# A change to a kernel

A Trainium2 kernel in Tile for eight cores. Each change is traced through the code before it is run; then its result is given, and at the end why.

## The inputs

From the reference program:

~~~python
kernel_name = 'mk_xattn_ffn_d2_seqx_r4_c0152f'
~~~

The reference program's inputs, by name, type and shape, before any split over the cores:

~~~text
x: bfloat16 [32, 128, 1024]
ctx_4096: bfloat16 [32, 128, 1024]
L0_xattn_Wq: bfloat16 [64, 128]
L0_xattn_bq: bfloat16 [64]
L0_xattn_Wk: bfloat16 [64, 128]
L0_xattn_bk: bfloat16 [64]
L0_xattn_Wv: bfloat16 [128, 128]
L0_xattn_bv: bfloat16 [128]
L0_ffn_weight: bfloat16 [1024, 1024]
L0_ffn_bias: bfloat16 [1024]
L0_ffn_gate_w: bfloat16 [8, 1024]
L0_ffn_in_channel_scale: bfloat16 [8, 1024]
L0_ffn_out_channel_scale: bfloat16 [8, 1024]
L1_xattn_Wq: bfloat16 [1024, 1024]
L1_xattn_bq: bfloat16 [1024]
L1_xattn_Wk: bfloat16 [1024, 1024]
L1_xattn_bk: bfloat16 [1024]
L1_ffn_A: bfloat16 [8, 16, 1024]
L1_ffn_B: bfloat16 [8, 1024, 16]
L1_ffn_Wr: bfloat16 [8, 1024]
L1_ffn_br: bfloat16 [8]
~~~

## The kernel

This version passes the check below.

~~~python
import concourse.bass as bass
import concourse.tile as tile
from concourse import mybir
from concourse.masks import make_identity
BF = mybir.dt.bfloat16
F32 = mybir.dt.float32
ALU = mybir.AluOpType
ACT = mybir.ActivationFunctionType
AX = mybir.AxisListType
PSUM = bass.MemoryType.PSUM
CORES = ("core_a", "core_b", "hbm")
NB = 4
GROUPS = [list(range(8))]
SHIFT = 50.0
def input_shard_spec():
    return {
        "x": (CORES, None, None),
        "ctx_4096": (CORES, None, None),
        "L0_ffn_weight": (CORES, None),
        "L0_ffn_gate_w": (None, CORES),
        "L1_xattn_Wk": (None, CORES),
        "L1_ffn_A": (None, None, CORES),
        "L1_ffn_B": (None, CORES, None),
        "L1_ffn_Wr": (None, CORES),
    }
def kernel(tc, ins, outs):
    nc = tc.nc
    out = outs[0]
    V, S, G, T = nc.vector, nc.scalar, nc.gpsimd, nc.tensor
    with (
        tc.sbuf_pool(name="const", bufs=1) as cp,
        tc.sbuf_pool(name="work", bufs=2) as wp,
        tc.tile_pool(name="psb", bufs=2, space=PSUM) as pb,
        tc.tile_pool(name="psa", bufs=2, space=PSUM) as pa,
        tc.tile_pool(name="pst", bufs=2, space=PSUM) as pt,
    ):
        def big():
            return pb.tile([128, 1024], F32, name="big", tag="big")
        def acc(n):
            return pa.tile([128, n], F32, name="acc", tag="acc")
        def trp(shape):
            return pt.tile(shape, BF, name="trp", tag="trp")
        ident = cp.tile([128, 128], BF, name="ident")
        make_identity(nc, ident[:])
        mhalf = cp.tile([128, 1], F32, name="mhalf")
        G.memset(mhalf[:], -0.5)
        wqk0 = cp.tile([64, 260], BF, name="wqk0")
        x_sb, c_sb = [], []
        for b in range(NB):
            x_sb.append(cp.tile([128, 1024], BF, name=f"x{b}"))
            c_sb.append(cp.tile([128, 1024], BF, name=f"c{b}"))
        nc.sync.dma_start(out=c_sb[0][:], in_=ins["ctx_4096"][0, :, :])
        nc.scalar.dma_start(out=wqk0[:, 130:258], in_=ins["L0_xattn_Wk"][:, :])
        nc.sync.dma_start(out=wqk0[:, 0:128], in_=ins["L0_xattn_Wq"][:, :])
        nc.scalar.dma_start(out=x_sb[0][:], in_=ins["x"][0, :, :])
        nc.sync.dma_start(out=wqk0[:, 128:129], in_=ins["L0_xattn_bq"][:].rearrange("(p o) -> p o", o=1))
        wv = cp.tile([128, 128], BF, name="wv")
        nc.sync.dma_start(out=wv[:], in_=ins["L0_xattn_Wv"][:, :])
        wsh = wp.tile([128, 1024], BF, name="osb", tag="osb")
        nc.sync.dma_start(out=wsh[:], in_=ins["L0_ffn_weight"][:, :])
        wk1 = cp.tile([128, 8, 128], BF, name="wk1")
        nc.sync.dma_start(out=wk1[:], in_=ins["L1_xattn_Wk"][:, :].rearrange("(d p) y -> p d y", p=128))
        nc.sync.dma_start(out=c_sb[1][:], in_=ins["ctx_4096"][1, :, :])
        nc.sync.dma_start(out=x_sb[1][:], in_=ins["x"][1, :, :])
        wq1 = wp.tile([128, 8, 1024], BF, name="P", tag="P", bufs=3)
        for h in range(2):
            nc.sync.dma_start(
                out=wq1[:, h * 4:(h + 1) * 4, :],
                in_=ins["L1_xattn_Wq"][h * 512:(h + 1) * 512, :].rearrange("(d p) x -> p d x", p=128),
            )
        for b in range(2, NB):
            nc.sync.dma_start(out=c_sb[b][:], in_=ins["ctx_4096"][b, :, :])
            nc.sync.dma_start(out=x_sb[b][:], in_=ins["x"][b, :, :])
        ash = cp.tile([128, 128], BF, name="ash")
        nc.gpsimd.dma_start(out=ash[:], in_=ins["L1_ffn_A"][:, :, :].rearrange("h r d -> (h r) d"))
        bsh = cp.tile([128, 8, 16], BF, name="bsh")
        nc.gpsimd.dma_start(out=bsh[:], in_=ins["L1_ffn_B"][:, :, :].rearrange("h o r -> o h r"))
        gws = cp.tile([128, 128], BF, name="gws")
        V.memset(gws[:], 0.0)
        nc.gpsimd.dma_start(out=gws[0:8, :], in_=ins["L1_ffn_Wr"][:, :])
        nc.gpsimd.dma_start(out=gws[8:16, :], in_=ins["L0_ffn_gate_w"][:, :])
        bq8 = cp.tile([128, 128], BF, name="bq8")
        V.memset(bq8[:], 0.0)
        nc.gpsimd.dma_start(out=bq8[0:8, :], in_=ins["L1_xattn_bq"][:].rearrange("(a p) -> a p", p=128))
        bv = cp.tile([128, 1], BF, name="bv")
        nc.gpsimd.dma_start(out=bv[:], in_=ins["L0_xattn_bv"][:].rearrange("(p o) -> p o", o=1))
        ics = cp.tile([128, 1024], BF, name="ics")
        ocs = cp.tile([128, 1024], BF, name="ocs")
        V.memset(ics[:], 0.0)
        V.memset(ocs[:], 0.0)
        nc.gpsimd.dma_start(out=ics[0:8, :], in_=ins["L0_ffn_in_channel_scale"][:, :])
        nc.gpsimd.dma_start(out=ocs[0:8, :], in_=ins["L0_ffn_out_channel_scale"][:, :])
        fbias = cp.tile([128, 1024], BF, name="fbias")
        nc.gpsimd.dma_start(
            out=fbias[:],
            in_=ins["L0_ffn_bias"][:].rearrange("(o n) -> o n", o=1).broadcast_to([128, 1024]))
        br = cp.tile([128, 8], BF, name="br")
        nc.gpsimd.dma_start(
            out=br[:], in_=ins["L1_ffn_br"][:].rearrange("(o n) -> o n", o=1).broadcast_to([128, 8]))
        ps = acc(129)
        T.matmul(ps[:, 0:128], wqk0[:, 0:128], wqk0[:, 130:258], start=True, stop=True)
        T.matmul(ps[:, 128:129], wqk0[:, 130:258], wqk0[:, 128:129], start=True, stop=True)
        a0 = cp.tile([128, 128], BF, name="a0")
        V.tensor_copy(a0[:], ps[:, 0:128])
        w0 = cp.tile([128, 1], F32, name="w0")
        V.tensor_copy(w0[:], ps[:, 128:129])
        nshift = cp.tile([128, 1], F32, name="nshift")
        V.memset(nshift[:], -SHIFT)
        tp = trp([128, 128])
        T.transpose(tp[:], wv[:], ident[:])
        wvt = cp.tile([128, 128], BF, name="wvt")
        V.tensor_copy(wvt[:], tp[:])
        def rstd(var, scale):
            ve = wp.tile([128, 2], F32, name="ve", tag="ve", bufs=4)
            G.tensor_scalar(ve[:, 0:1], var, scale, 1e-5, op0=ALU.mult, op1=ALU.add)
            G.tensor_tensor(ve[:, 1:2], ve[:, 0:1], mhalf[:], ALU.pow)
            return ve[:, 1:2]
        def ln_apply(src, mean, rs):
            o = wp.tile([128, 1024], BF, name="lnx", tag="lnx", bufs=3)
            V.tensor_scalar(o[:], src[:], mean, rs, op0=ALU.subtract, op1=ALU.mult)
            return o
        def ln_full(src):
            st = wp.tile([128, 2, 6], F32, name="st", tag="st", bufs=4)
            V.bn_stats(st[:, 0, :], src[:, 0:512])
            V.bn_stats(st[:, 1, :], src[:, 512:1024])
            mv = wp.tile([128, 2], F32, name="mv", tag="mv", bufs=4)
            V.bn_aggr(mv[:], st[:])
            return ln_apply(src, mv[:, 0:1], rstd(mv[:, 1:2], 1.0))
        def ln_sum(src, ssum):
            m = wp.tile([128, 3], F32, name="mm", tag="mm", bufs=4)
            V.tensor_scalar(m[:, 0:1], ssum, 1.0 / 1024.0, None, op0=ALU.mult)
            V.tensor_scalar(m[:, 1:2], ssum, -1.0 / 1024.0, None, op0=ALU.mult)
            sq = wp.tile([128, 1024], BF, name="sq", tag="sq", bufs=1)
            S.activation(sq[:], src[:], ACT.Square, bias=m[:, 1:2], accum_out=m[:, 2:3])
            return ln_apply(src, m[:, 0:1], rstd(m[:, 2:3], 1.0 / 1024.0))
        W1 = 1296
        W2 = 1026
        pay1 = cp.tile([128, W1], BF, name="pay1")
        all1 = cp.tile([128, 8, W1], BF, name="all1")
        pay2 = cp.tile([128, W2], BF, name="pay2")
        all2 = cp.tile([128, 8, W2], BF, name="all2")
        bqc = cp.tile([128, 8], BF, name="bqc")
        def shard_w():
            tp = trp([128, 8, 128])
            for h in range(8):
                T.transpose(tp[:, h, :], wsh[:, h * 128:(h + 1) * 128], ident[:])
            S.activation(pay1[:, 0:1024], tp[:].rearrange("p a b -> p (a b)"), ACT.Sign)
            tp = trp([128, 4, 128])
            T.transpose(tp[:, 0, :], ash[:], ident[:])
            T.transpose(tp[:, 1, :], gws[:], ident[:])
            T.transpose(tp[:, 2, :], bsh[:].rearrange("o h r -> o (h r)"), ident[:])
            T.transpose(tp[:, 3, :], bq8[:], ident[:])
            V.tensor_copy(pay1[:, 1024:1168], tp[:, 0:2, :].rearrange("p a b -> p (a b)")[:, 0:144])
            V.tensor_copy(pay1[:, 1168:1296], tp[:, 2, :])
            V.tensor_copy(bqc[:], tp[:, 3, 0:8])
        def m_half(h):
            mp = acc(512)
            for d in range(8):
                T.matmul(mp[:], wk1[:, d, :], wq1[:, d, h * 512:(h + 1) * 512], start=(d == 0), stop=(d == 7))
            V.tensor_copy(pay2[:, h * 512:(h + 1) * 512], mp[:])
        def m_rest():
            up = acc(1)
            for d in range(8):
                T.matmul(up[:], wk1[:, d, :], bqc[:, d:d + 1], start=(d == 0), stop=(d == 7))
            V.memset(pay2[:, 1024:1026], 0.0)
            V.tensor_copy(pay2[:, 1024:1025], up[:])
            with tc.collective(replica_groups=GROUPS, shared_outs=[all1[:], all2[:]], sems=2) as cc:
                n1 = cc.remote_dma_broadcast_einops(all1[:], pay1[:], remote_sem=cc.sems[0], repeat="R p f -> S p R f")
                n2 = cc.remote_dma_broadcast_einops(all2[:], pay2[:], remote_sem=cc.sems[1], repeat="R p f -> S p R f")
                cc.wait_inc(cc.sems[0], n1, acquire=[all1[:]])
                cc.wait_inc(cc.sems[1], n2, acquire=[all2[:]])
        ct = cp.tile([128, 8, 512], BF, name="ct")
        vsb = []
        for i in range(2):
            v_ = cp.tile([128, 8, 129], BF, name=f"v{i}")
            G.memset(v_[:, :, 128:129], 1.0)
            vsb.append(v_)
        hs, Ps, x1s, ons, ops, xls = {}, {}, {}, {}, {}, {}
        def a_h(b):
            c = c_sb[b]
            gp = big()
            for h in range(2):
                T.matmul(gp[:, h * 512:(h + 1) * 512], a0[:], c[:, h * 512:(h + 1) * 512], start=True, stop=True)
            hs[b] = wp.tile([128, 1024], BF, name="h", tag="h")
            V.tensor_scalar(hs[b][:], gp[:], w0[:], None, op0=ALU.add)
            Ps[b] = wp.tile([128, 8, 1024], BF, name="P", tag="P", bufs=3)
        def a_ln(b):
            xls[b] = ln_full(x_sb[b])
        def a_v(b):
            vp = big()
            for s in range(8):
                T.matmul(vp[:, s * 128:(s + 1) * 128], xls[b][:, s * 128:(s + 1) * 128], wvt[:], start=True, stop=True)
            V.tensor_copy(vsb[b % 2][:, :, 0:128], vp[:].rearrange("p (a b) -> p a b", b=128))
        def a_r(b, s):
            rp = big()
            for h in range(2):
                T.matmul(rp[:, h * 512:(h + 1) * 512], c_sb[b][:, s * 128:(s + 1) * 128],
                         hs[b][:, h * 512:(h + 1) * 512], start=True, stop=True)
            S.activation(Ps[b][:, s, :], rp[:], ACT.Exp, bias=nshift[:])
        def a_pv(b, j):
            if j == 0:
                ons[b] = wp.tile([128, 8, 128], BF, name="on", tag="on")
            if j % 3 == 0:
                ops[b] = pa.tile([128, 3, 129], F32, name="acc", tag="acc")
            op = ops[b]
            for s in range(8):
                T.matmul(op[:, j % 3, :], Ps[b][:, s, j * 128:(j + 1) * 128], vsb[b % 2][:, s, :],
                         start=(s == 0), stop=(s == 7))
            if j % 3 == 2 or j == 7:
                n = j % 3 + 1
                j0 = j - n + 1
                rd = wp.tile([128, 3, 1], F32, name="rd", tag="rd", bufs=4)
                V.reciprocal(rd[:, 0:n, :], op[:, 0:n, 128:129])
                V.tensor_tensor(ons[b][:, j0:j0 + n, :], op[:, 0:n, 0:128],
                                rd[:, 0:n, :].broadcast_to([128, n, 128]), ALU.mult)
        def a_fin(b):
            tp = trp([128, 1024])
            for j in range(8):
                T.transpose(tp[:, j * 128:(j + 1) * 128], ons[b][:, j, :], ident[:])
            x1 = wp.tile([128, 1024], BF, name="x1", tag="x1", bufs=4)
            ss = wp.tile([128, 1], F32, name="ss1", tag="ss1", bufs=4)
            V.scalar_tensor_tensor(x1[:], tp[:], bv[:], x_sb[b][:], op0=ALU.add, op1=ALU.add, accum_out=ss[:])
            x1s[b] = (x1, ss)
        def a_ct(b):
            tp = trp([128, 8, 128])
            for j in range(8):
                T.transpose(tp[:, j, :], c_sb[b][:, j * 128:(j + 1) * 128], ident[:])
            V.tensor_copy(ct[:, :, b * 128:(b + 1) * 128], tp[:])
        ht = cp.tile([128, 8, 512], BF, name="ht")
        def a_H(xb):
            hp = acc(512)
            for y in range(8):
                T.matmul(hp[:], all2[:, y, xb * 128:(xb + 1) * 128], ct[:, y, :], start=(y == 0), stop=(y == 7))
            S.copy(ht[:, xb, :], hp[:])
        a_h(0)
        a_ln(0)
        for s in range(3):
            a_r(0, s)
        shard_w()
        a_r(0, 3)
        a_v(0)
        a_r(0, 4)
        a_h(1)
        a_ln(1)
        for s in range(5, 8):
            a_r(0, s)
        m_half(0)
        m_half(1)
        m_rest()
        for b in range(1, NB):
            for s in range(8):
                a_r(b, s)
                a_pv(b - 1, s)
                if s == 1:
                    a_v(b)
                if s == 3 and b + 1 < NB:
                    a_h(b + 1)
                    a_ln(b + 1)
                if s == 5:
                    a_ct(b - 1)
            a_fin(b - 1)
        a_ct(3)
        a_H(0)
        for j in range(8):
            a_pv(3, j)
            if j % 2 == 1 and j < 7:
                a_H(j // 2 + 1)
        a_fin(3)
        for xb in range(4, 8):
            a_H(xb)
        cup = pa.tile([128, 512], F32, name="acc", tag="acc")
        upad = wp.tile([128, 8, 128], BF, name="xs", tag="xs")
        G.memset(upad[:], 0.0)
        V.tensor_copy(upad[:, :, 0:1], all2[:, :, 1024:1025])
        for y in range(8):
            T.matmul(cup[:], upad[:, y, :], ct[:, y, :], start=(y == 0), stop=(y == 7))
        cu = cp.tile([128, 512], BF, name="cu")
        V.tensor_copy(cu[:], cup[:])
        one0 = cp.tile([128, 128], BF, name="one0")
        G.memset(one0[:], 0.0)
        G.memset(one0[0:1, :], 1.0)
        rpads = []
        for i in range(2):
            r_ = cp.tile([128, 128], BF, name=f"rpad{i}")
            G.memset(r_[:], 0.0)
            rpads.append(r_)
        def transpose_tok(src, tag):
            tp = trp([128, 8, 128])
            for j in range(8):
                T.transpose(tp[:, j, :], src[:, j * 128:(j + 1) * 128], ident[:])
            o = wp.tile([128, 8, 128], BF, name="xT", tag="xT", bufs=4)
            S.copy(o[:], tp[:])
            return o
        def softmax8(lg, width, scale, tag):
            nm = wp.tile([128, 1], F32, name="nm", tag="nm" + tag, bufs=3)
            V.tensor_reduce(nm[:], lg, axis=AX.X, op=ALU.max, negate=True)
            if scale != 1.0:
                nm2 = wp.tile([128, 1], F32, name="nm2", tag="nm2" + tag, bufs=3)
                V.tensor_scalar(nm2[:], nm[:], scale, None, op0=ALU.mult)
                nm = nm2
            e = wp.tile([128, width], BF if width > 8 else F32, name="e", tag="e" + tag, bufs=3)
            dn = wp.tile([128, 2], F32, name="dn", tag="dn" + tag, bufs=3)
            S.activation(e[:], lg, ACT.Exp, bias=nm[:], scale=scale, accum_out=dn[:, 0:1])
            V.reciprocal(dn[:, 1:2], dn[:, 0:1])
            return e, dn
        def chain(b):
            x1, ss1 = x1s[b]
            x1b = wp.tile([128, 1024], BF, name="x1b", tag="x1b")
            G.tensor_tensor(x1b[:], x1[:], fbias[:], ALU.add)
            xl = ln_sum(x1, ss1[:])
            yield
            xT = transpose_tok(xl, "f")
            yield
            lp = acc(8)
            for h in range(8):
                T.matmul(lp[:], xT[:, h, :], all1[:, h, 1160:1168], start=(h == 0), stop=(h == 7))
            e, dn = softmax8(lp[:], 8, 1.0, "g")
            rpad = rpads[b % 2]
            V.tensor_scalar(rpad[:, 0:8], e[:], dn[:, 1:2], None, op0=ALU.mult)
            yield
            tp = trp([128, 128])
            T.transpose(tp[:], rpad[:], ident[:])
            rT = wp.tile([128, 128], BF, name="rT", tag="rT")
            V.tensor_copy(rT[:], tp[:])
            yield
            ip = big()
            for h in range(8):
                T.matmul(ip[:, h * 128:(h + 1) * 128], ics[:, h * 128:(h + 1) * 128], rT[:], start=True, stop=True)
            xs = wp.tile([128, 8, 128], BF, name="xs", tag="xs")
            V.tensor_tensor(xs[:], xT[:], ip[:].rearrange("p (a b) -> p a b", b=128), ALU.mult)
            yield
            op = big()
            for h in range(2):
                T.matmul(op[:, h * 512:(h + 1) * 512], rT[:], ocs[:, h * 512:(h + 1) * 512], start=True, stop=True)
            osb = wp.tile([128, 1024], BF, name="osb", tag="osb")
            S.copy(osb[:], op[:])
            yield
            fp = big()
            for h in range(8):
                for r in range(2):
                    T.matmul(fp[:, r * 512:(r + 1) * 512], xs[:, h, :],
                             all1[:, r * 4:(r + 1) * 4, h * 128:(h + 1) * 128], start=(h == 0), stop=(h == 7))
            pr = wp.tile([128, 1024], BF, name="pr", tag="pr")
            V.tensor_tensor(pr[:], fp[:], osb[:], ALU.mult)
            x2 = wp.tile([128, 1024], BF, name="x2", tag="x2", bufs=3)
            ss2 = wp.tile([128, 1], F32, name="ss2", tag="ss2", bufs=4)
            V.scalar_tensor_tensor(x2[:], pr[:], 1.0, x1b[:], op0=ALU.mult, op1=ALU.add, accum_out=ss2[:])
            xl = ln_sum(x2, ss2[:])
            yield
            xT = transpose_tok(xl, "x")
            yield
            sp = acc(128)
            for k in range(8):
                T.matmul(sp[:], xT[:, k, :], ht[:, k, b * 128:(b + 1) * 128], start=(k == 0), stop=False)
            T.matmul(sp[:], one0[:], cu[:, b * 128:(b + 1) * 128], start=False, stop=True)
            e, dn = softmax8(sp[:], 128, 1.0 / 32.0, "x")
            yield
            tp = trp([128, 128])
            T.transpose(tp[:], e[:], ident[:])
            aT = wp.tile([128, 128], BF, name="aT", tag="aT")
            V.tensor_copy(aT[:], tp[:])
            yield
            ap_ = big()
            for h in range(2):
                T.matmul(ap_[:, h * 512:(h + 1) * 512], aT[:], c_sb[b][:, h * 512:(h + 1) * 512],
                         start=True, stop=True)
            x3 = wp.tile([128, 1024], BF, name="x3", tag="x3", bufs=3)
            ss3 = wp.tile([128, 1], F32, name="ss3", tag="ss3", bufs=4)
            V.scalar_tensor_tensor(x3[:], ap_[:], dn[:, 1:2], x2[:], op0=ALU.mult, op1=ALU.add, accum_out=ss3[:])
            xl = ln_sum(x3, ss3[:])
            yield
            xT = transpose_tok(xl, "l")
            yield
            lp = acc(136)
            for d in range(8):
                T.matmul(lp[:], xT[:, d, :], all1[:, d, 1024:1160], start=(d == 0), stop=(d == 7))
            lg = wp.tile([128, 8], F32, name="lg", tag="lg")
            V.tensor_tensor(lg[:], lp[:, 128:136], br[:], ALU.add)
            e, dn = softmax8(lg[:], 8, 1.0, "l")
            sc = wp.tile([128, 8, 1], F32, name="sc", tag="sc")
            V.tensor_scalar(sc[:, :, 0], e[:], dn[:, 1:2], 16.0, op0=ALU.mult, op1=ALU.mult)
            lo = wp.tile([128, 8, 16], BF, name="lo", tag="lo")
            V.tensor_tensor(lo[:], lp[:, 0:128].rearrange("p (e r) -> p e r", r=16),
                            sc[:].broadcast_to([128, 8, 16]), ALU.mult)
            yield
            tp = trp([128, 128])
            T.transpose(tp[:], lo[:].rearrange("p e r -> p (e r)"), ident[:])
            lT = wp.tile([128, 128], BF, name="lT", tag="lT")
            V.tensor_copy(lT[:], tp[:])
            yield
            fp = big()
            for h in range(2):
                T.matmul(fp[:, h * 512:(h + 1) * 512], lT[:], all1[:, h * 4:(h + 1) * 4, 1168:1296],
                         start=True, stop=True)
            o = wp.tile([128, 1024], BF, name="o", tag="o", bufs=2)
            V.tensor_tensor(o[:], fp[:], x3[:], ALU.add)
            send(b, o)
            yield
        def send(b, o):
            ev = wp.tile([128, 8, 1024], BF, name="P", tag="P", bufs=3)
            with tc.collective(replica_groups=GROUPS, shared_outs=[ev[:]], sems=1) as cc:
                n = cc.remote_dma_broadcast_einops(ev[:], o[:], remote_sem=cc.sems[0], repeat="R p f -> S p R f")
                cc.wait_inc(cc.sems[0], n, acquire=[ev[:]])
            nc.sync.dma_start(
                out=out[:, :, :].rearrange("(r b) p f -> p b r f", b=NB)[:, b, :, :], in_=ev[:])
        SKEW = 4
        gens = [chain(b) for b in range(NB)]
        live = [True] * NB
        step = 0
        while any(live):
            for b in range(NB):
                if live[b] and step >= b * SKEW:
                    try:
                        next(gens[b])
                    except StopIteration:
                        live[b] = False
            step += 1
~~~

## The check

Each version is built for the chip and then run in the instruction-level simulator with its race detector on. The run must end, and the outputs must be finite and agree with the reference within bounds. A version can fail by a data race, a semaphore race, a deadlock, NaN or inf, wrong values, a read of memory that it has not written, or a refusal by the build. The simulator fills memory that was never written with NaN and refuses most reads of bytes that still belong to an earlier tile. Tile gives a tile its slot at its first write; tiles of one tag take their slots in the order in which the code first writes them, while other ready work may be reordered; a deadlock over slots is found when the kernel is built.

## Change 1, to the kernel above

~~~diff
--- before.py
+++ after.py
@@ -56,7 +56,7 @@
         nc.sync.dma_start(out=wqk0[:, 128:129], in_=ins["L0_xattn_bq"][:].rearrange("(p o) -> p o", o=1))
         wv = cp.tile([128, 128], BF, name="wv")
         nc.sync.dma_start(out=wv[:], in_=ins["L0_xattn_Wv"][:, :])
-        wsh = wp.tile([128, 1024], BF, name="osb", tag="osb")
+        wsh = wp.tile([128, 1024], BF, name="osb", tag="osb", bufs=3)
         nc.sync.dma_start(out=wsh[:], in_=ins["L0_ffn_weight"][:, :])
         wk1 = cp.tile([128, 8, 128], BF, name="wk1")
         nc.sync.dma_start(out=wk1[:], in_=ins["L1_xattn_Wk"][:, :].rearrange("(d p) y -> p d y", p=128))
@@ -116,7 +116,7 @@
             G.tensor_tensor(ve[:, 1:2], ve[:, 0:1], mhalf[:], ALU.pow)
             return ve[:, 1:2]
         def ln_apply(src, mean, rs):
-            o = wp.tile([128, 1024], BF, name="lnx", tag="lnx", bufs=3)
+            o = wp.tile([128, 1024], BF, name="lnx", tag="lnx", bufs=4)
             V.tensor_scalar(o[:], src[:], mean, rs, op0=ALU.subtract, op1=ALU.mult)
             return o
         def ln_full(src):
@@ -217,7 +217,7 @@
             tp = trp([128, 1024])
             for j in range(8):
                 T.transpose(tp[:, j * 128:(j + 1) * 128], ons[b][:, j, :], ident[:])
-            x1 = wp.tile([128, 1024], BF, name="x1", tag="x1", bufs=4)
+            x1 = x_sb[b]
             ss = wp.tile([128, 1], F32, name="ss1", tag="ss1", bufs=4)
             V.scalar_tensor_tensor(x1[:], tp[:], bv[:], x_sb[b][:], op0=ALU.add, op1=ALU.add, accum_out=ss[:])
             x1s[b] = (x1, ss)
@@ -232,6 +232,150 @@
             for y in range(8):
                 T.matmul(hp[:], all2[:, y, xb * 128:(xb + 1) * 128], ct[:, y, :], start=(y == 0), stop=(y == 7))
             S.copy(ht[:, xb, :], hp[:])
+        cu = cp.tile([128, 512], BF, name="cu")
+        one0 = cp.tile([128, 128], BF, name="one0")
+        G.memset(one0[:], 0.0)
+        G.memset(one0[0:1, :], 1.0)
+        def a_cu():
+            cup = pa.tile([128, 512], F32, name="acc", tag="acc")
+            upad = wp.tile([128, 8, 128], BF, name="xs", tag="xs", bufs=3)
+            G.memset(upad[:], 0.0)
+            V.tensor_copy(upad[:, :, 0:1], all2[:, :, 1024:1025])
+            for y in range(8):
+                T.matmul(cup[:], upad[:, y, :], ct[:, y, :], start=(y == 0), stop=(y == 7))
+            V.tensor_copy(cu[:], cup[:])
+        rpads = []
+        for i in range(2):
+            r_ = cp.tile([128, 128], BF, name=f"rpad{i}")
+            G.memset(r_[:], 0.0)
+            rpads.append(r_)
+        def transpose_tok(src, tag):
+            tp = trp([128, 8, 128])
+            for j in range(8):
+                T.transpose(tp[:, j, :], src[:, j * 128:(j + 1) * 128], ident[:])
+            o = wp.tile([128, 8, 128], BF, name="xT", tag="xT", bufs=4)
+            S.copy(o[:], tp[:])
+            return o
+        def softmax8(lg, width, scale, tag):
+            nm = wp.tile([128, 1], F32, name="nm", tag="nm" + tag, bufs=3)
+            V.tensor_reduce(nm[:], lg, axis=AX.X, op=ALU.max, negate=True)
+            if scale != 1.0:
+                nm2 = wp.tile([128, 1], F32, name="nm2", tag="nm2" + tag, bufs=3)
+                V.tensor_scalar(nm2[:], nm[:], scale, None, op0=ALU.mult)
+                nm = nm2
+            e = wp.tile([128, width], BF if width > 8 else F32, name="e", tag="e" + tag, bufs=3)
+            dn = wp.tile([128, 2], F32, name="dn", tag="dn" + tag, bufs=3)
+            S.activation(e[:], lg, ACT.Exp, bias=nm[:], scale=scale, accum_out=dn[:, 0:1])
+            V.reciprocal(dn[:, 1:2], dn[:, 0:1])
+            return e, dn
+        def chain(b):
+            x1, ss1 = x1s[b]
+            xl = ln_sum(x1, ss1[:])
+            G.tensor_tensor(x1[:], x1[:], fbias[:], ALU.add)
+            yield
+            xT = transpose_tok(xl, "f")
+            yield
+            lp = acc(8)
+            for h in range(8):
+                T.matmul(lp[:], xT[:, h, :], all1[:, h, 1160:1168], start=(h == 0), stop=(h == 7))
+            e, dn = softmax8(lp[:], 8, 1.0, "g")
+            rpad = rpads[b % 2]
+            V.tensor_scalar(rpad[:, 0:8], e[:], dn[:, 1:2], None, op0=ALU.mult)
+            yield
+            tp = trp([128, 128])
+            T.transpose(tp[:], rpad[:], ident[:])
+            rT = wp.tile([128, 128], BF, name="rT", tag="rT")
+            V.tensor_copy(rT[:], tp[:])
+            yield
+            ip = big()
+            for h in range(8):
+                T.matmul(ip[:, h * 128:(h + 1) * 128], ics[:, h * 128:(h + 1) * 128], rT[:], start=True, stop=True)
+            xs = wp.tile([128, 8, 128], BF, name="xs", tag="xs", bufs=3)
+            V.tensor_tensor(xs[:], xT[:], ip[:].rearrange("p (a b) -> p a b", b=128), ALU.mult)
+            yield
+            op = big()
+            for h in range(2):
+                T.matmul(op[:, h * 512:(h + 1) * 512], rT[:], ocs[:, h * 512:(h + 1) * 512], start=True, stop=True)
+            osb = wp.tile([128, 1024], BF, name="osb", tag="osb", bufs=3)
+            S.copy(osb[:], op[:])
+            yield
+            fp = big()
+            for h in range(8):
+                for r in range(2):
+                    T.matmul(fp[:, r * 512:(r + 1) * 512], xs[:, h, :],
+                             all1[:, r * 4:(r + 1) * 4, h * 128:(h + 1) * 128], start=(h == 0), stop=(h == 7))
+            pr = wp.tile([128, 1024], BF, name="pr", tag="pr", bufs=3)
+            V.tensor_tensor(pr[:], fp[:], osb[:], ALU.mult)
+            x2 = x1
+            ss2 = wp.tile([128, 1], F32, name="ss2", tag="ss2", bufs=4)
+            V.scalar_tensor_tensor(x2[:], pr[:], 1.0, x1[:], op0=ALU.mult, op1=ALU.add, accum_out=ss2[:])
+            xl = ln_sum(x2, ss2[:])
+            yield
+            xT = transpose_tok(xl, "x")
+            yield
+            sp = acc(128)
+            for k in range(8):
+                T.matmul(sp[:], xT[:, k, :], ht[:, k, b * 128:(b + 1) * 128], start=(k == 0), stop=False)
+            T.matmul(sp[:], one0[:], cu[:, b * 128:(b + 1) * 128], start=False, stop=True)
+            e, dn = softmax8(sp[:], 128, 1.0 / 32.0, "x")
+            yield
+            tp = trp([128, 128])
+            T.transpose(tp[:], e[:], ident[:])
+            aT = wp.tile([128, 128], BF, name="aT", tag="aT")
+            V.tensor_copy(aT[:], tp[:])
+            yield
+            ap_ = big()
+            for h in range(2):
+                T.matmul(ap_[:, h * 512:(h + 1) * 512], aT[:], c_sb[b][:, h * 512:(h + 1) * 512],
+                         start=True, stop=True)
+            x3 = x1
+            ss3 = wp.tile([128, 1], F32, name="ss3", tag="ss3", bufs=4)
+            V.scalar_tensor_tensor(x3[:], ap_[:], dn[:, 1:2], x2[:], op0=ALU.mult, op1=ALU.add, accum_out=ss3[:])
+            xl = ln_sum(x3, ss3[:])
+            yield
+            xT = transpose_tok(xl, "l")
+            yield
+            lp = acc(136)
+            for d in range(8):
+                T.matmul(lp[:], xT[:, d, :], all1[:, d, 1024:1160], start=(d == 0), stop=(d == 7))
+            lg = wp.tile([128, 8], F32, name="lg", tag="lg")
+            V.tensor_tensor(lg[:], lp[:, 128:136], br[:], ALU.add)
+            e, dn = softmax8(lg[:], 8, 1.0, "l")
+            sc = wp.tile([128, 8, 1], F32, name="sc", tag="sc")
+            V.tensor_scalar(sc[:, :, 0], e[:], dn[:, 1:2], 16.0, op0=ALU.mult, op1=ALU.mult)
+            lo = wp.tile([128, 8, 16], BF, name="lo", tag="lo")
+            V.tensor_tensor(lo[:], lp[:, 0:128].rearrange("p (e r) -> p e r", r=16),
+                            sc[:].broadcast_to([128, 8, 16]), ALU.mult)
+            yield
+            tp = trp([128, 128])
+            T.transpose(tp[:], lo[:].rearrange("p e r -> p (e r)"), ident[:])
+            lT = wp.tile([128, 128], BF, name="lT", tag="lT")
+            V.tensor_copy(lT[:], tp[:])
+            yield
+            fp = big()
+            for h in range(2):
+                T.matmul(fp[:, h * 512:(h + 1) * 512], lT[:], all1[:, h * 4:(h + 1) * 4, 1168:1296],
+                         start=True, stop=True)
+            o = wp.tile([128, 1024], BF, name="o", tag="o", bufs=2)
+            V.tensor_tensor(o[:], fp[:], x3[:], ALU.add)
+            send(b, o)
+            yield
+        def send(b, o):
+            ev = wp.tile([128, 8, 1024], BF, name="P", tag="P", bufs=3)
+            with tc.collective(replica_groups=GROUPS, shared_outs=[ev[:]], sems=1) as cc:
+                n = cc.remote_dma_broadcast_einops(ev[:], o[:], remote_sem=cc.sems[0], repeat="R p f -> S p R f")
+                cc.wait_inc(cc.sems[0], n, acquire=[ev[:]])
+            nc.sync.dma_start(
+                out=out[:, :, :].rearrange("(r b) p f -> p b r f", b=NB)[:, b, :, :], in_=ev[:])
+        gens = {}
+        def adv(b, n=1):
+            for _ in range(n):
+                if b not in gens:
+                    gens[b] = chain(b)
+                try:
+                    next(gens[b])
+                except StopIteration:
+                    return
         a_h(0)
         a_ln(0)
         for s in range(3):
@@ -258,160 +402,22 @@
                     a_ln(b + 1)
                 if s == 5:
                     a_ct(b - 1)
+                if b > 1:
+                    adv(b - 2)
             a_fin(b - 1)
         a_ct(3)
-        a_H(0)
         for j in range(8):
             a_pv(3, j)
-            if j % 2 == 1 and j < 7:
-                a_H(j // 2 + 1)
+            adv(2)
+            if j % 2 == 1:
+                a_H(j // 2)
         a_fin(3)
+        a_cu()
         for xb in range(4, 8):
+            adv(3)
             a_H(xb)
-        cup = pa.tile([128, 512], F32, name="acc", tag="acc")
-        upad = wp.tile([128, 8, 128], BF, name="xs", tag="xs")
-        G.memset(upad[:], 0.0)
-        V.tensor_copy(upad[:, :, 0:1], all2[:, :, 1024:1025])
-        for y in range(8):
-            T.matmul(cup[:], upad[:, y, :], ct[:, y, :], start=(y == 0), stop=(y == 7))
-        cu = cp.tile([128, 512], BF, name="cu")
-        V.tensor_copy(cu[:], cup[:])
-        one0 = cp.tile([128, 128], BF, name="one0")
-        G.memset(one0[:], 0.0)
-        G.memset(one0[0:1, :], 1.0)
-        rpads = []
-        for i in range(2):
-            r_ = cp.tile([128, 128], BF, name=f"rpad{i}")
-            G.memset(r_[:], 0.0)
-            rpads.append(r_)
-        def transpose_tok(src, tag):
-            tp = trp([128, 8, 128])
-            for j in range(8):
-                T.transpose(tp[:, j, :], src[:, j * 128:(j + 1) * 128], ident[:])
-            o = wp.tile([128, 8, 128], BF, name="xT", tag="xT", bufs=4)
-            S.copy(o[:], tp[:])
-            return o
-        def softmax8(lg, width, scale, tag):
-            nm = wp.tile([128, 1], F32, name="nm", tag="nm" + tag, bufs=3)
-            V.tensor_reduce(nm[:], lg, axis=AX.X, op=ALU.max, negate=True)
-            if scale != 1.0:
-                nm2 = wp.tile([128, 1], F32, name="nm2", tag="nm2" + tag, bufs=3)
-                V.tensor_scalar(nm2[:], nm[:], scale, None, op0=ALU.mult)
-                nm = nm2
-            e = wp.tile([128, width], BF if width > 8 else F32, name="e", tag="e" + tag, bufs=3)
-            dn = wp.tile([128, 2], F32, name="dn", tag="dn" + tag, bufs=3)
-            S.activation(e[:], lg, ACT.Exp, bias=nm[:], scale=scale, accum_out=dn[:, 0:1])
-            V.reciprocal(dn[:, 1:2], dn[:, 0:1])
-            return e, dn
-        def chain(b):
-            x1, ss1 = x1s[b]
-            x1b = wp.tile([128, 1024], BF, name="x1b", tag="x1b")
-            G.tensor_tensor(x1b[:], x1[:], fbias[:], ALU.add)
-            xl = ln_sum(x1, ss1[:])
-            yield
-            xT = transpose_tok(xl, "f")
-            yield
-            lp = acc(8)
-            for h in range(8):
-                T.matmul(lp[:], xT[:, h, :], all1[:, h, 1160:1168], start=(h == 0), stop=(h == 7))
-            e, dn = softmax8(lp[:], 8, 1.0, "g")
-            rpad = rpads[b % 2]
-            V.tensor_scalar(rpad[:, 0:8], e[:], dn[:, 1:2], None, op0=ALU.mult)
-            yield
-            tp = trp([128, 128])
-            T.transpose(tp[:], rpad[:], ident[:])
-            rT = wp.tile([128, 128], BF, name="rT", tag="rT")
-            V.tensor_copy(rT[:], tp[:])
-            yield
-            ip = big()
-            for h in range(8):
-                T.matmul(ip[:, h * 128:(h + 1) * 128], ics[:, h * 128:(h + 1) * 128], rT[:], start=True, stop=True)
-            xs = wp.tile([128, 8, 128], BF, name="xs", tag="xs")
-            V.tensor_tensor(xs[:], xT[:], ip[:].rearrange("p (a b) -> p a b", b=128), ALU.mult)
-            yield
-            op = big()
-            for h in range(2):
-                T.matmul(op[:, h * 512:(h + 1) * 512], rT[:], ocs[:, h * 512:(h + 1) * 512], start=True, stop=True)
-            osb = wp.tile([128, 1024], BF, name="osb", tag="osb")
-            S.copy(osb[:], op[:])
-            yield
-            fp = big()
-            for h in range(8):
-                for r in range(2):
-                    T.matmul(fp[:, r * 512:(r + 1) * 512], xs[:, h, :],
-                             all1[:, r * 4:(r + 1) * 4, h * 128:(h + 1) * 128], start=(h == 0), stop=(h == 7))
-            pr = wp.tile([128, 1024], BF, name="pr", tag="pr")
-            V.tensor_tensor(pr[:], fp[:], osb[:], ALU.mult)
-            x2 = wp.tile([128, 1024], BF, name="x2", tag="x2", bufs=3)
-            ss2 = wp.tile([128, 1], F32, name="ss2", tag="ss2", bufs=4)
-            V.scalar_tensor_tensor(x2[:], pr[:], 1.0, x1b[:], op0=ALU.mult, op1=ALU.add, accum_out=ss2[:])
-            xl = ln_sum(x2, ss2[:])
-            yield
-            xT = transpose_tok(xl, "x")
-            yield
-            sp = acc(128)
-            for k in range(8):
-                T.matmul(sp[:], xT[:, k, :], ht[:, k, b * 128:(b + 1) * 128], start=(k == 0), stop=False)
-            T.matmul(sp[:], one0[:], cu[:, b * 128:(b + 1) * 128], start=False, stop=True)
-            e, dn = softmax8(sp[:], 128, 1.0 / 32.0, "x")
-            yield
-            tp = trp([128, 128])
-            T.transpose(tp[:], e[:], ident[:])
-            aT = wp.tile([128, 128], BF, name="aT", tag="aT")
-            V.tensor_copy(aT[:], tp[:])
-            yield
-            ap_ = big()
-            for h in range(2):
-                T.matmul(ap_[:, h * 512:(h + 1) * 512], aT[:], c_sb[b][:, h * 512:(h + 1) * 512],
-                         start=True, stop=True)
-            x3 = wp.tile([128, 1024], BF, name="x3", tag="x3", bufs=3)
-            ss3 = wp.tile([128, 1], F32, name="ss3", tag="ss3", bufs=4)
-            V.scalar_tensor_tensor(x3[:], ap_[:], dn[:, 1:2], x2[:], op0=ALU.mult, op1=ALU.add, accum_out=ss3[:])
-            xl = ln_sum(x3, ss3[:])
-            yield
-            xT = transpose_tok(xl, "l")
-            yield
-            lp = acc(136)
-            for d in range(8):
-                T.matmul(lp[:], xT[:, d, :], all1[:, d, 1024:1160], start=(d == 0), stop=(d == 7))
-            lg = wp.tile([128, 8], F32, name="lg", tag="lg")
-            V.tensor_tensor(lg[:], lp[:, 128:136], br[:], ALU.add)
-            e, dn = softmax8(lg[:], 8, 1.0, "l")
-            sc = wp.tile([128, 8, 1], F32, name="sc", tag="sc")
-            V.tensor_scalar(sc[:, :, 0], e[:], dn[:, 1:2], 16.0, op0=ALU.mult, op1=ALU.mult)
-            lo = wp.tile([128, 8, 16], BF, name="lo", tag="lo")
-            V.tensor_tensor(lo[:], lp[:, 0:128].rearrange("p (e r) -> p e r", r=16),
-                            sc[:].broadcast_to([128, 8, 16]), ALU.mult)
-            yield
-            tp = trp([128, 128])
-            T.transpose(tp[:], lo[:].rearrange("p e r -> p (e r)"), ident[:])
-            lT = wp.tile([128, 128], BF, name="lT", tag="lT")
-            V.tensor_copy(lT[:], tp[:])
-            yield
-            fp = big()
-            for h in range(2):
-                T.matmul(fp[:, h * 512:(h + 1) * 512], lT[:], all1[:, h * 4:(h + 1) * 4, 1168:1296],
-                         start=True, stop=True)
-            o = wp.tile([128, 1024], BF, name="o", tag="o", bufs=2)
-            V.tensor_tensor(o[:], fp[:], x3[:], ALU.add)
-            send(b, o)
-            yield
-        def send(b, o):
-            ev = wp.tile([128, 8, 1024], BF, name="P", tag="P", bufs=3)
-            with tc.collective(replica_groups=GROUPS, shared_outs=[ev[:]], sems=1) as cc:
-                n = cc.remote_dma_broadcast_einops(ev[:], o[:], remote_sem=cc.sems[0], repeat="R p f -> S p R f")
-                cc.wait_inc(cc.sems[0], n, acquire=[ev[:]])
-            nc.sync.dma_start(
-                out=out[:, :, :].rearrange("(r b) p f -> p b r f", b=NB)[:, b, :, :], in_=ev[:])
-        SKEW = 4
-        gens = [chain(b) for b in range(NB)]
-        live = [True] * NB
-        step = 0
-        while any(live):
+        for k in range(4):
+            adv(3)
+        for k in range(20):
             for b in range(NB):
-                if live[b] and step >= b * SKEW:
-                    try:
-                        next(gens[b])
-                    except StopIteration:
-                        live[b] = False
-            step += 1
+                adv(b)
~~~

### Trace

1. Hunks in order.
 - `wsh`: tag "osb" goes from 2 to 3 buffers.
 - `ln_apply`: tag "lnx" goes from 3 to 4.
 - `a_fin`: `x1 = x_sb[b]` replaces the "x1" tile, so the sum is written in place.
 - `cu`, `one0`, `rpads`, the helpers, `chain` and `send` move above the schedule, and the cup block becomes `a_cu()`. "xs" and "pr" go to 3 buffers. `x1b`, `x2` and `x3` become the same bytes as `x1`.
 - Schedule: `adv(b - 2)` enters the attention loop, `adv(2)` the tail loop and `adv(3)` the `a_H` loop. Four more `adv(3)` and 20 rounds over all chains follow. The skewed loop goes.

2. Chain segments between yields: 1 LN; 2 transpose; 3 gate; 4 rT; 5 xs; 6 osb; 7 fp, x2, LN; 8 transpose; 9 scores and softmax; 10 aT; 11 x3, LN; 12 transpose; 13 lp; 14 lT; 15 output and send. The 16th call ends the generator. `adv` catches StopIteration, and a finished generator raises it again, so 20 rounds are harmless.

3. Does a chain start before its input exists? At b=1, `if b > 1` skips. `a_fin(0)` ends b=1. At b=2, eight `adv(0)` run segments 1–8. `a_fin(1)` ends b=2, and b=3 runs chain 1 segments 1–8. `a_fin(2)` ends b=3, then the j loop runs chain 2 segments 1–8. `a_fin(3)` precedes `adv(3)`, called 4 + 4 times. Each `x1s[b]` is set first.

4. Do segments read `all1`, `ht` or `cu` early? Segment 3 reads `all1[:, h, 1160:1168]`, and `m_rest()` with its `cc.wait_inc(..., acquire=[all1[:]])` stands before the b loop. `ht` and `cu` are first read in segment 9, first reached in round 0 of the last loop. By then `a_H(0..3)` ran at j=1,3,5,7, then `a_cu()`, then `a_H(4..7)`. `a_ct(0..2)` at s=5 and `a_ct(3)` fill all of `ct` before them.

5. Names: `send` is defined after `chain`, but before any segment 15. `cu`, `one0` and `rpads` are bound before calls. `one0` and both `rpads` get full memsets, so the padding is defined.

6. In-place values. `a_fin` writes `x_sb[b]` with the same position as `in1`; the earlier readers, `bn_stats` and `ln_apply` in `a_ln(b)`, are earlier in the code, so Tile tracks the write-after-read. In segment 1, `xl = ln_sum(x1, ss1[:])` now precedes `G.tensor_tensor(x1[:], x1[:], fbias[:], ALU.add)`. The norm therefore sees x1 without the bias, while segment 7 adds `pr` to x1 plus bias, as formerly through `x1b`. Could Pool overwrite x1 while Square or the normalising op reads it? Both are recorded readers of the tile, and Tile makes the waits. Segment 7 reads x1 as `in1` and writes it at equal addresses; segment 11 likewise. Segment 15 reads x3. Old x1 and x2 have no later reader. All of these were bf16 tiles already, so the roundings match.

7. Operands: the Vector ops with accumulator keep the same dtypes, and each has at most one PSUM tensor (`tp`, `ap_`). The Pool add has only SBUF operands. SBUF falls: 8 + 4 + 6 + 6 KiB go, and osb, lnx, xs and pr add 2 KiB each.

8. PSUM: big 2×2 banks, acc 2, trp 2, total 8, unchanged. Is acc exhausted by interleaving? At b=2, s=2 `a_pv` closes its group of three, then segment 3 takes `lp`; a new group starts at s=3. In the tail, j=1 holds op and `a_H(0)`: two slots. j=2 closes op, then `lp`. j=3 opens op beside `a_H(1)`. j=5 closes op before `a_H(2)`. j=6 opens another, j=7 closes it before `a_H(3)`. Two suffice.

9. "xT", 4 slots, needs care because segment 8's tile now lives until the final rounds. Code order: c0s2, c0s8, c1s2, c1s8, c2s2, c2s8, c3s2, c3s8. The s2 tiles die in segment 5. At c3s2 the live ones are c0s8, c1s8, c2s8 and c3s2: exactly four. c3s8 takes the slot that c3s2 leaves. In strict rotation c2s8 would need c0s8's slot, freed only by chain 0 segment 9, whose acc tile follows chain 3's `lp`; that would be a cycle. Tile allocates from a pool of free slots, so c2s8 takes a free one.

10. "lnx", 4 slots: long-lived tiles are at most one attention tile plus a chain tile until segment 11, where one round writes four, all read in the next round. Four fit.

11. Softmax tags "ex" and "dnx" have 3 slots, yet round 0 runs segment 9 for four chains. Is it a cycle? Chain 3's exp needs e0 released (chain 0 segment 10) and dn0 released (the x3 op of chain 0 segment 11). Chain 0 segment 10 needs trp after c3s8's, which is earlier. Segment 11 needs aT0 and a big slot whose predecessors are chain 3's segment 6 and 7 tiles. None depends on chain 3 segment 9, so other ready work proceeds and the slot frees.

12. "aT", 2 slots: aT2 waits for chain 0's segment 11 matmuls. tp2 and tp3 may then fill trp, but segment 11 uses only big. Chain 0 segment 12's trp follows tp3, which waits on e3, which waits on chain 0 segment 11: no cycle.

13. "lo", 2 slots: lo2 waits for chain 0 segment 14's transpose, whose trp follows c3s12, independent of lo. lp2 and lp3 hold both acc slots, which segment 14 does not need. lT2 waits on chain 0 segment 15's matmul in big. sc and lg release within segment 13. All acyclic.

14. "o" and "P": o2 waits on `send(0)`; the fourth ev waits on the first ev's output DMA. Neither waits on later work. `upad` and `xs` share three slots; `upad` ends in `a_cu`. Mixed `bufs` on a tag: both sites of osb and of xs say 3.

15. `rpads[b % 2]`: chain 2 rewrites `rpads[0]` after chain 0's segment 4; chain 3 after chain 1. The order is tracked.

16. Weighing: no fault found. The riskiest point is slots: four live "xT" tiles and four chains on three "dnx" slots, closed by allocation from free slots and by chain 0's segments 10 and 11 not depending on chain 3's segment 9. The riskiest new access is Pool's in-place bias add, closed by its place after `ln_sum`. A pass is forecast, with a slot deadlock as the main remaining risk.

Verdict before the run: it passes the check (chance of passing: 77 in 100).

### Result

The version passed the check.

## Why change 1 passed

A near version deadlocked:

~~~text
concourse.bass_interp.DeadlockException: Deadlock detected!
Tile x2_1361 (needed by I-1363, InstTensorScalarPtr from kernel.py::312) is waiting for a slot of tag 'x2' (without tag= or offset=, a tile's tag is its name) of pool 'work' (bufs=3); all of that tag's slots are held by x2_1173, x2_695, x2_938.
If the tiles on a line above must be live at the same time, raise bufs= for their tag or give some of them another tag.
Core 0, ins I-1365, InstTensorScalarPtr from kernel.py::131 deadlocked waiting for instruction I-1363, InstTensorScalarPtr from kernel.py::312 to complete in instruction I-1365
[cut]
~~~

From that version to this one (the hunks that bear on the fault; 5 others are left out):

~~~diff
--- before.py
+++ after.py
@@ -218,5 +218,5 @@
             for j in range(8):
                 T.transpose(tp[:, j * 128:(j + 1) * 128], ons[b][:, j, :], ident[:])
-            x1 = wp.tile([128, 1024], BF, name="x1", tag="x1", bufs=4)
+            x1 = x_sb[b]
             ss = wp.tile([128, 1], F32, name="ss1", tag="ss1", bufs=4)
             V.scalar_tensor_tensor(x1[:], tp[:], bv[:], x_sb[b][:], op0=ALU.add, op1=ALU.add, accum_out=ss[:])
@@ -271,7 +271,6 @@
         def chain(b):
             x1, ss1 = x1s[b]
-            x1b = wp.tile([128, 1024], BF, name="x1b", tag="x1b")
-            G.tensor_tensor(x1b[:], x1[:], fbias[:], ALU.add)
             xl = ln_sum(x1, ss1[:])
+            G.tensor_tensor(x1[:], x1[:], fbias[:], ALU.add)
             yield
             xT = transpose_tok(xl, "f")
@@ -306,9 +305,9 @@
                     T.matmul(fp[:, r * 512:(r + 1) * 512], xs[:, h, :],
                              all1[:, r * 4:(r + 1) * 4, h * 128:(h + 1) * 128], start=(h == 0), stop=(h == 7))
-            pr = wp.tile([128, 1024], BF, name="pr", tag="pr")
+            pr = wp.tile([128, 1024], BF, name="pr", tag="pr", bufs=3)
             V.tensor_tensor(pr[:], fp[:], osb[:], ALU.mult)
-            x2 = wp.tile([128, 1024], BF, name="x2", tag="x2", bufs=3)
+            x2 = x1
             ss2 = wp.tile([128, 1], F32, name="ss2", tag="ss2", bufs=4)
-            V.scalar_tensor_tensor(x2[:], pr[:], 1.0, x1b[:], op0=ALU.mult, op1=ALU.add, accum_out=ss2[:])
+            V.scalar_tensor_tensor(x2[:], pr[:], 1.0, x1[:], op0=ALU.mult, op1=ALU.add, accum_out=ss2[:])
             xl = ln_sum(x2, ss2[:])
             yield
@@ -330,5 +329,5 @@
                 T.matmul(ap_[:, h * 512:(h + 1) * 512], aT[:], c_sb[b][:, h * 512:(h + 1) * 512],
                          start=True, stop=True)
-            x3 = wp.tile([128, 1024], BF, name="x3", tag="x3", bufs=3)
+            x3 = x1
             ss3 = wp.tile([128, 1], F32, name="ss3", tag="ss3", bufs=4)
             V.scalar_tensor_tensor(x3[:], ap_[:], dn[:, 1:2], x2[:], op0=ALU.mult, op1=ALU.add, accum_out=ss3[:])
~~~

It could most easily have broken at the residual carried across the pause. Each chain stops after segment 8 (`adv(0)`, `adv(1)`, `adv(2)`, `adv(3)`: eight calls each) and resumes only in the final rounds. So all four segment-7 sums are alive until their `x3` op in segment 11.

The near version put them in tag 'x2' with bufs=3. Its message shows x2_695, x2_938 and x2_1173 holding every slot, with x2_1361 waiting: likely chains 0, 1, 2 and then 3.

Waiting could not help. Chain 3's x2 feeds its `ln_sum`, then its segment-8 transpose. Chain 0's segment-10 `trp` tile is first written after that one, because tiles of one tag follow code order (the stated rule of the check). Segment 11, which releases the first x2, needs segment 10. That closes the cycle.

`x1 = x_sb[b]` and `x2 = x1` give each chain its own tile in the `const` pool, so this wait no longer exists. `x3 = x1` removes a like cycle on three x3 slots, through chain 0's segment-14 `trp` after chain 3's segment 12 (not run).

Values survive because `ln_sum(x1, ss1[:])` now precedes the Pool bias add, and Tile orders the overwrites behind recorded readers. In the original kernel, `SKEW = 4` places a chain's segment 11, the last read of its x2, in the same step as the next chain's segment 7 and before it, so in code order one x2 tile is alive at a time.

On a chip. No chip run of this version is shown, and a pass in the simulator leaves that open.

The trace in hindsight. Step 9 came nearest: it counts four tiles alive across the pause, but for "xT". Step 16 names a slot deadlock as the main remaining risk, but the trace never names the cycle that the near version met: steps 1, 6 and 7 treat the replaced x2 and x3 tiles only as values and space, so the slot cycle that their replacement removes is missing. The pass settles the slot doubts of steps 9 and 11 to 13 for this build, and agrees with step 9's reading that any free slot may be taken. That reading rests on the described allocation from a free pool, not on a printed line.

To carry over. When a staged chain is paused partway for several batches, count the tiles alive across the pause against `bufs` for every tag, residuals included, and check whether the release lies behind a same-tag tile of the waiting batch.
